# A change to a kernel

A Trainium2 kernel in Tile for eight cores. Each change is traced through the code before it is run; then its result is given, and at the end why.

## The inputs

From the reference program:

~~~python
kernel_name = 'mk_conv_preact_d1_conv_nchw64_r2_bae7de'
_drawn_inputs = setup_float32
def setup_float32(seed: int=0):
    np.random.seed(seed)
    _w = jnp.asarray
    def _rec_inputs():
        import jax
        import jax.numpy as jnp
        _gk = jax.random.key(0)
        x = -9.26e-05 + 0.9999 * jax.random.normal(jax.random.fold_in(_gk, 1), (16, 32, 96, 96), jnp.float32)
        return x
    x = _rec_inputs()
    def _L0_conv_setup():
        import jax, jax.numpy as jnp
        import numpy as np
        NUM_FEAT = 32
        N_EXPERTS = 7
        RES_SCALE = 1.0
        def _conv2d_same(x_nchw, w_oihw, b):
            y = jax.lax.conv_general_dilated(x_nchw, w_oihw, window_strides=(1, 1), padding='SAME', dimension_numbers=('NCHW', 'OIHW', 'NCHW'))
            return y + b[None, :, None, None]
        key = jax.random.key(0)
        ks = jax.random.split(key, 12)
        B, C, H, W = (16, NUM_FEAT, 96, 96)
        s = 0.05
        inp = {'x': jax.random.normal(ks[0], (B, C, H, W), jnp.float32), 'conv1_w': jax.random.normal(ks[1], (C, C, 3, 3), jnp.float32) * s, 'conv1_b': jax.random.normal(ks[2], (C,), jnp.float32) * s, 'conv2_w': jax.random.normal(ks[3], (C, C, 3, 3), jnp.float32) * s, 'conv2_b': jax.random.normal(ks[4], (C,), jnp.float32) * s, 'experts_w1': jax.random.normal(ks[5], (N_EXPERTS, C, C, 3, 3), jnp.float32) * s, 'experts_b1': jax.random.normal(ks[6], (N_EXPERTS, C), jnp.float32) * s, 'experts_w2': jax.random.normal(ks[7], (N_EXPERTS, C, C, 3, 3), jnp.float32) * s, 'experts_b2': jax.random.normal(ks[8], (N_EXPERTS, C), jnp.float32) * s, 'gate_w': jax.random.normal(ks[9], (N_EXPERTS, C), jnp.float32) * (1.0 / np.sqrt(C)), 'gate_b': jax.random.normal(ks[10], (N_EXPERTS,), jnp.float32) * 0.01}
        return inp
    _L0_conv_all = _L0_conv_setup()
    _L0_conv_in = {k: v for k, v in _L0_conv_all.items() if k in ('conv1_w', 'conv1_b', 'conv2_w', 'conv2_b', 'experts_w1', 'experts_b1', 'experts_w2', 'experts_b2', 'gate_w', 'gate_b')}
    del _L0_conv_all
    return {'x': x, 'L0_conv_conv1_w': _L0_conv_in['conv1_w'], 'L0_conv_conv1_b': _L0_conv_in['conv1_b'], 'L0_conv_conv2_w': _L0_conv_in['conv2_w'], 'L0_conv_conv2_b': _L0_conv_in['conv2_b'], 'L0_conv_experts_w1': _L0_conv_in['experts_w1'], 'L0_conv_experts_b1': _L0_conv_in['experts_b1'], 'L0_conv_experts_w2': _L0_conv_in['experts_w2'], 'L0_conv_experts_b2': _L0_conv_in['experts_b2'], 'L0_conv_gate_w': _L0_conv_in['gate_w'], 'L0_conv_gate_b': _L0_conv_in['gate_b']}
def setup_float32(seed=0):
    import zlib
    import numpy as np
    out = dict(_drawn_inputs(seed))
    spreads = {}
    factors = {'L0_conv_conv1_b': 3.598,
     'L0_conv_experts_b1': 8.0,
     'L0_conv_experts_b2': 5.905,
     'L0_conv_gate_w': 64.0,
     'L0_conv_gate_b': 36.976}
    for name, (base, spread) in spreads.items():
        noise = np.random.default_rng([zlib.crc32(name.encode()), seed]).standard_normal(out[name].shape)
        drawn = base * np.exp(spread * noise) if base else spread * noise
        out[name] = jnp.asarray(drawn.astype(out[name].dtype))
    for name, factor in factors.items():
        out[name] = (out[name] * factor).astype(out[name].dtype)
    return out
def setup_inputs():
    return {k: jnp.asarray(v).astype(jnp.bfloat16) for k, v in setup_float32(0).items()}
~~~

## The kernel

This version passes the check below.

~~~python
import numpy as np
from concourse import mybir
from concourse.libnrt import PhysicalAddress, get_dma_mask_from_physical, logical_to_physical_core_id
F32 = mybir.dt.float32
BF = mybir.dt.bfloat16
ACT = mybir.ActivationFunctionType
ALU = mybir.AluOpType
ET = mybir.EngineType
C, H, W = 32, 96, 96
HW = H * W
CHUNKS = ([4] * 6, [4] * 6)
FRAC = 1536 / 9216
NBN = 3
UNITS = {(0, k): [[0], [1], [2], [3]] for k in range(6)}
UNITS.update({(1, k): [[0], [1], [2], [3]] if k < 3 else [[0, 1], [2, 3]] for k in range(6)})
WP, C0 = 100, 2
T0 = 2
def input_shard_spec():
    return {"x": (("core_a", "core_b", "hbm"), None, None, None)}
def kernel(tc, ins, outs):
    nc = tc.nc
    x, out = ins["x"], outs[0]
    p = lambda k: ins["L0_conv_" + k]
    pp = np.arange(128)
    sel_np = (pp[:, None] // 4 == pp[None, :] % 32).astype(np.float32) * FRAC
    mk_np = np.zeros((128, 24), np.float32)
    for q in range(128):
        mk_np[q, q // 32] = 1.0
        mk_np[q, 8 + 4 + q // 32] = 1.0
        if q < 8:
            mk_np[q, 16 + q] = 1.0
    diag_np = (pp[:, None] % 32 == np.arange(32)[None, :]).astype(np.float32)
    ind_np = (pp[:, None] % 4 == np.arange(4)[None, :]).astype(np.float32) / FRAC
    consts_dram = nc.inline_tensor(np.concatenate([sel_np, mk_np, diag_np, ind_np], axis=1).astype(np.float32), name="selconst")
    import contextlib
    with contextlib.ExitStack() as es:
        cp = es.enter_context(tc.sbuf_pool(name="cp", bufs=1))
        ps1p = es.enter_context(tc.psum_pool(name="ps1p", bufs=4))
        ps2p = es.enter_context(tc.psum_pool(name="ps2p", bufs=2))
        psm = es.enter_context(tc.psum_pool(name="psm", bufs=1))
        order = [(s, k) for s in range(2) for k in range(len(CHUNKS[s]))]
        slots = {}
        for s, k in order:
            slots[s, k] = cp.tile([128, 8, CHUNKS[s][k] * W], BF, name=f"slot{s}_{k}")
        units = [(s, k, u) for s, k in order for u in UNITS.get((s, k), [[0, 1, 2, 3]])]
        cc = es.enter_context(
            tc.collective(
                replica_groups=[list(range(8))], shared_outs=[slots[o][:] for o in order], sems=len(units)
            )
        )
        manual = contextlib.ExitStack()
        manual.enter_context(tc.manual_schedule())
        F = [cp.tile([128, 24 * W], BF, name=f"F{s}") for s in range(2)]
        X4 = [cp.tile([128, 51, WP], BF, name=f"X4_{s}") for s in range(2)]
        Y4 = [cp.tile([128, 51, W], BF, name=f"Y4_{s}") for s in range(2)]
        def chunk_view(dram, s, k):
            r = CHUNKS[s][k]
            row0 = 4 * sum(CHUNKS[s][:k])
            return dram[:, row0 : row0 + 4 * r, :].rearrange("c (i r) w -> i c (r w)", i=4)
        def foff(s, k):
            return sum(CHUNKS[s][:k]) * W
        def load_F(s, a, b, eng):
            eng.dma_start(out=F[s][:, a:b], in_=x[s].rearrange("c (q h) w -> c q (h w)", q=4)[:, :, a:b])
        def load_X(s, lo, hi, eng, js=(0, 1)):
            v = x[s].rearrange("c (t j) w -> j c t w", j=2)
            for j in js:
                eng.dma_start(
                    out=X4[s][32 * j : 32 * j + 32, lo + T0 : hi + T0, C0 : C0 + W], in_=v[j, :, lo:hi, :]
                )
        def zero_pads(s):
            nc.vector.memset(X4[s][:, :, C0 - 1 : C0 + W + 1 : W + 1], 0.0)
            nc.vector.memset(X4[s][0:64, 0:2, C0 : C0 + W], 0.0)
            nc.vector.memset(X4[s][0:64, 50:51, C0 : C0 + W], 0.0)
            nc.vector.memset(X4[s][64:128, 0:1, C0 : C0 + W], 0.0)
            nc.vector.memset(X4[s][64:128, 49:51, C0 : C0 + W], 0.0)
        wraw = [cp.tile([128, 2, 288], BF, name=f"wraw{ci}") for ci in (1, 2)]
        we = [p(f"experts_w{ci}").rearrange("e o i h w -> (e o) (i h w)") for ci in (1, 2)]
        wb = [p(f"conv{ci}_w").rearrange("o i h w -> o (i h w)") for ci in (1, 2)]
        gb = cp.tile([128, 7], BF, name="gb")
        cst = cp.tile([128, 188], F32, name="cst")
        sel = cst[:, 0:128]
        diag = cst[:, 152:184]
        shuf = cp.tile([128, 128], BF, name="shuf")
        sel2 = cp.tile([128, 128], F32, name="sel2")
        bt = cp.tile([8, 2, 4, 32], BF, name="bt")
        load_F(0, 0, 512, nc.sync)
        load_F(0, 512, 1280, nc.sync)
        nc.sync.dma_start(out=gb[:], in_=p("gate_b")[:].rearrange("(o e) -> o e", o=1).broadcast_to([128, 7]))
        load_F(0, 1280, 1792, nc.sync)
        load_F(0, 1792, 2304, nc.sync)
        def load_wraw(ci, k, eng):
            if k == 0:
                eng.dma_start(out=wraw[ci][:, 0, :], in_=we[ci][0:128, :])
            else:
                eng.dma_start(out=wraw[ci][0:96, 1, :], in_=we[ci][128:224, :])
                eng.dma_start(out=wraw[ci][96:128, 1, :], in_=wb[ci])
        def load_bt(ci, eng):
            b = p(f"experts_b{ci + 1}").rearrange("e (u o) -> e u o", u=1)
            eng.dma_start(out=bt[0:7, ci], in_=b.broadcast_to([7, 4, 32]))
            b = p(f"conv{ci + 1}_b").rearrange("(e u o) -> e u o", e=1, u=1)
            eng.dma_start(out=bt[7:8, ci], in_=b.broadcast_to([1, 4, 32]))
        nc.gpsimd.dma_start(out=cst[:], in_=consts_dram[:])
        load_bt(0, nc.gpsimd)
        load_wraw(1, 1, nc.gpsimd)
        load_bt(1, nc.gpsimd)
        load_X(0, 0, 10, nc.sync, (0,))
        load_wraw(0, 0, nc.sync)
        load_X(0, 0, 10, nc.sync, (1,))
        load_wraw(0, 1, nc.sync)
        load_X(0, 10, 18, nc.sync, (0,))
        load_wraw(1, 0, nc.sync)
        load_X(0, 10, 18, nc.sync, (1,))
        load_X(0, 18, 34, nc.sync)
        load_X(0, 34, 48, nc.sync)
        load_F(1, 0, 1152, nc.sync)
        load_F(1, 1152, 2304, nc.sync)
        load_X(1, 0, 18, nc.sync, (0,))
        dum = cp.tile([128, 1], F32, name="dum")
        zw = cp.tile([128, 640], BF, name="zw")
        nc.vector.memset(dum[:], 1.0)
        nc.vector.memset(zw[:], 0.0)
        nc.scalar.activation(dum[:], dum[:], ACT.Exp)
        zero_pads(0)
        zero_pads(1)
        Dg = [cp.tile([128, 2, 32], BF, name=f"Dg{s}") for s in range(2)]
        for s in range(2):
            nc.vector.memset(Dg[s][:], 0.0)
        for s in range(2):
            nc.vector.memset(Y4[s][0:64, T0 - 1 : T0, :], 0.0)
            nc.vector.memset(Y4[s][64:128, T0 + 47 : T0 + 48, :], 0.0)
        warm_ps = ps2p.tile([128, 2, 256], F32, name="ps2")
        def warm(n):
            for _ in range(n):
                nc.tensor.matmul(warm_ps[:].rearrange("p a b -> p (a b)"), lhsT=zw[:, 512:640], rhs=zw[:, 0:512], start=True, stop=True)
        warm(10)
        nmax = cp.tile([128, 1], F32, name="nmax")
        ex = cp.tile([128, 8], F32, name="ex")
        esum = cp.tile([128, 1], F32, name="esum")
        rs = cp.tile([128, 1], F32, name="rs")
        gp = cp.tile([128, 2], F32, name="gp")
        g8 = cp.tile([128, 1], BF, name="g8")
        gjunk = cp.tile([128, 3, 8], F32, name="gjunk")
        GRb = [cp.tile([128, 32], BF, name=f"GRb{k}") for k in range(2)]
        ST = [dict() for _ in range(2)]
        def stats_dve(s, a, b):
            if "st" not in ST[s]:
                ST[s].update(st=cp.tile([128, NBN if s == 0 else 5, 6], F32, name=f"st{s}"), ns=0)
            nc.vector.bn_stats(out=ST[s]["st"][:, ST[s]["ns"], :], in_=F[s][:, a:b])
            ST[s]["ns"] += 1
        def stats_act(s, a, b, parts=(0, 1)):
            if "ac" not in ST[s]:
                ST[s]["ac"] = cp.tile([128, 2], F32, name=f"ac{s}")
            ac = ST[s]["ac"]
            junk = cp.tile([128, b - a], BF, name=f"junk{s}{parts[0]}")
            src = F[s][:, a:b]
            sc = 1.0 / (HW * FRAC)
            if 0 in parts:
                nc.scalar.activation(junk[:], src, ACT.Copy, scale=sc, accum_out=ac[:, 0:1])
            if 1 in parts:
                nc.scalar.activation(junk[:], src, ACT.Square, scale=float(np.sqrt(sc)), accum_out=ac[:, 1:2])
        def stats_aggr(s):
            mv = cp.tile([128, 2], F32, name=f"mv{s}")
            nc.vector.bn_aggr(out=mv[:], in_=ST[s]["st"][:].rearrange("p a b -> p (a b)"))
            ST[s]["mv"] = mv
        def stats_comb(s):
            mv = ST[s]["mv"]
            nc.vector.scalar_tensor_tensor(
                out=mv[:, 1:2], in0=mv[:, 0:1], scalar=mv[:, 0:1], in1=mv[:, 1:2], op0=ALU.mult, op1=ALU.add
            )
        def stats_mm_act(s):
            sps = psm.tile([128, 512], F32, name="bps")
            nc.tensor.matmul(sps[:, 0:2], lhsT=sel, rhs=ST[s]["ac"][:], start=True, stop=False)
            ST[s]["sps"] = sps
        def stats_mm(s):
            if "sps" not in ST[s]:
                ST[s]["sps"] = psm.tile([128, 512], F32, name="bps")
            nc.tensor.matmul(ST[s]["sps"][:, 0:2], lhsT=sel2[:] if s else sel, rhs=ST[s]["mv"][:], start=(s == 1), stop=True)
        def stats_var(s):
            sps = ST[s]["sps"]
            ms = cp.tile([128, 1], F32, name=f"ms{s}")
            var = cp.tile([128, 1], F32, name=f"var{s}")
            r = cp.tile([128, 1], F32, name=f"r{s}")
            mh = cp.tile([128, 2], BF, name=f"mh{s}")
            nc.vector.tensor_scalar(
                out=var[:], in0=sps[:, 0:1], scalar1=sps[:, 0:1], scalar2=1e-5, op0=ALU.mult, op1=ALU.subtract
            )
            nc.vector.tensor_copy(ms[:], sps[:, 0:1])
            nc.vector.tensor_scalar(
                out=var[:], in0=sps[:, 1:2], scalar1=var[:], scalar2=1e-5, op0=ALU.subtract, op1=ALU.max
            )
            nc.vector.tensor_scalar(out=mh[:, 0:1], in0=ms[:], scalar1=-1.0, scalar2=None, op0=ALU.mult)
            nc.vector.reciprocal(var[:], var[:])
            nc.vector.scalar_tensor_tensor(
                out=mh[:, 1:2], in0=ms[:], scalar=-1.0, in1=mh[:, 0:1], op0=ALU.mult, op1=ALU.subtract
            )
            ST[s].update(ms=ms, r=r, mh=mh, var=var)
        def stats_sqrt(s):
            nc.scalar.activation(ST[s]["r"][:], ST[s]["var"][:], ACT.Sqrt)
        def pad(s, which, eng):
            m = ST[s]["ms"]
            if which == "cols":
                v, z, ps = X4[s][:, :, C0 - 1 : C0 + W + 1 : W + 1], zw[:, 0:102].rearrange("p (a b) -> p a b", b=2), slice(0, 128)
            else:
                ps, t = {"top0": (slice(0, 64), 1), "top1": (slice(64, 128), 0), "bot0": (slice(0, 64), 50),
                         "bot1": (slice(64, 128), 49)}[which]
                v, z = X4[s][ps, t, C0 : C0 + W], zw[ps, 0:W]
            if eng is nc.scalar:
                nc.scalar.activation(v, z, ACT.Identity, bias=m[ps, :])
            else:
                eng.tensor_scalar(out=v, in0=z, scalar1=m[ps, :], scalar2=None, op0=ALU.add)
        def copy_half(s, lo, hi, eng=nc.vector):
            (eng.copy if eng is nc.scalar else eng.tensor_copy)(
                X4[s][64:128, lo + T0 - 1 : hi + T0 - 1, C0 : C0 + W], X4[s][0:64, lo + T0 : hi + T0, C0 : C0 + W]
            )
        wps = psm.tile([128, 512], F32, name="wps")
        def mix(ci, wacc):
            wv = wraw[ci][:].rearrange("p k (i a) -> p k a i", a=9)
            wacc = wacc.rearrange("p (d j o) -> p d j o", d=3, j=2)
            for g, j in ((3, 0), (0, 1)):
                nc.tensor.matmul(
                    wacc[32 * g : 32 * g + 32, :, j, :], lhsT=zw[:, 0:32], rhs=zw[:, 0:96], start=True, stop=True
                )
            for step in range(12):
                for g in range(4):
                    steps = [(j, d, k) for j in range(2) if 0 <= g - j <= 2 for d in range(3) for k in range(2)]
                    if step >= len(steps):
                        continue
                    j, d, k = steps[step]
                    nc.tensor.matmul(
                        wacc[32 * g : 32 * g + 32, d, j, :], lhsT=wv[:, k, (g - j) * 3 + d, :], rhs=GRb[k][:],
                        start=(k == 0), stop=(k == 1),
                    )
        W1 = [cp.tile([128, 3, 2, 32], BF, name=f"W1_{s}") for s in range(2)]
        W2 = cp.tile([128, 3, 2, 32], BF, name="W2")
        W1f = cp.tile([128, 192], F32, name="W1f")
        def scale_w1(s):
            dst = W1[s][:].rearrange("p a b c -> p (a b c)")
            if s:
                nc.vector.tensor_scalar(out=dst, in0=W1f[:], scalar1=ST[s]["r"][:], scalar2=None, op0=ALU.mult)
            else:
                nc.scalar.activation(dst, wps[:, 0:192], ACT.Copy, scale=ST[s]["r"][:])
        kb = cp.tile([128, 2], F32, name="kb")
        def kbias_mm(ci):
            nc.tensor.matmul(
                ST[0]["bps"][:, 4 + ci : 5 + ci], lhsT=bt[:, ci].rearrange("e g o -> e (g o)"), rhs=g8[0:8, :],
                start=True, stop=True, skip_group_check=True,
            )
        O = {o: slots[o][:, 0, :] for o in order}
        def bias1_mm(s):
            mh = ST[s]["mh"]
            ps = ST[s]["bps"]
            for di in range(3):
                for g in range(4):
                    nc.tensor.matmul(
                        ps[32 * g : 32 * g + 32, 2:4], lhsT=W1[s][:, di, 0, :], rhs=mh[:], start=(di == 0),
                        stop=(di == 2), skip_group_check=True,
                    )
        def bias1(s):
            b1 = cp.tile([128, 1], F32, name=f"b1_{s}")
            ps = ST[s]["bps"]
            nc.vector.tensor_scalar(
                out=b1[:], in0=ps[:, 2:3], scalar1=ps[:, 3:4], scalar2=kb[:, 0:1] if s else ps[:, 4:5], op0=ALU.add,
                op1=ALU.add,
            )
            ST[s]["b1"] = b1
        def residual_r1(s):
            r1 = cp.tile([128, 1], F32, name=f"r1_{s}")
            nc.vector.tensor_scalar(out=r1[:], in0=ST[s]["r"][:], scalar1=1.0, scalar2=None, op0=ALU.add)
            ST[s]["r1"] = r1
        def residual_diag(s, j):
            q = slice(32 * j, 32 * j + 32)
            nc.vector.tensor_scalar(
                out=Dg[s][q, j, :], in0=diag[q, :], scalar1=ST[s]["r1"][q, :], scalar2=None, op0=ALU.mult
            )
        def residual_coef(s):
            residual_r1(s)
            residual_diag(s, 0)
            residual_diag(s, 1)
        def residual_be(s):
            be = cp.tile([128, 1], F32, name=f"be_{s}")
            nc.vector.scalar_tensor_tensor(
                out=be[:], in0=ST[s]["ms"][:, 0:1], scalar=ST[s]["r"][:], in1=kb[:, 1:2] if s else ST[s]["bps"][:, 5:6],
                op0=ALU.mult, op1=ALU.subtract,
            )
            ST[s]["be"] = be
        def residual_neg(s):
            be = ST[s]["be"]
            nc.vector.tensor_scalar(out=be[:], in0=be[:], scalar1=-1.0, scalar2=None, op0=ALU.mult)
        def residual_bias(s):
            residual_be(s)
            residual_neg(s)
        G1 = [(1, -1), (0, 0), (1, 0), (0, 1)]
        DX = [(1, slice(0, 96), slice(0, 96)), (0, slice(1, 96), slice(0, 95)), (2, slice(0, 95), slice(1, 96))]
        def conv1_mm(s, t, n):
            ps = ps1p.tile([128, 512], F32, name="ps1")
            acc = ps[:, 0 : n * W].rearrange("p (n w) -> p n w", w=W)
            for d in range(3):
                for g, (j, sh) in enumerate(G1):
                    a = t + sh + T0
                    nc.tensor.matmul(
                        acc[32 * g : 32 * g + 32], lhsT=W1[s][:, d, j, :],
                        rhs=X4[s][:, a : a + n, C0 - 1 + d : C0 - 1 + d + W],
                        start=(d == 0), stop=(d == 2), skip_group_check=True,
                    )
            return ps
        def evac1(s, ps, t, n, eng, pa=0, pb=128, skip=0):
            n -= skip
            dst = Y4[s][pa:pb, t + skip + T0 : t + skip + n + T0, :].rearrange("p n w -> p (n w)")
            src = ps[pa:pb, skip * W : (skip + n) * W]
            b1 = ST[s]["b1"][pa:pb, :]
            if eng is nc.scalar:
                nc.scalar.activation(dst, src, ACT.Relu, bias=b1)
            else:
                nc.vector.tensor_scalar(out=dst, in0=src, scalar1=b1, scalar2=0.0, op0=ALU.add, op1=ALU.max)
        def half_mm(s, t, na, nb, split=0, pss=None):
            pss = pss or [ps1p.tile([128, 512], F32, name="ps1") for _ in range(2 if split else 1)]
            for d in range(3):
                for g in range(4):
                    j, sh = G1[g % 2]
                    n = (na, nb)[g // 2]
                    a = t + (na if g >= 2 else 0) + sh + T0
                    nc.tensor.matmul(
                        pss[split * (g // 2)][32 * g : 32 * g + 32, 0 : n * W].rearrange("p (n w) -> p n w", w=W),
                        lhsT=W1[s][:, d, j, :], rhs=X4[s][:, a : a + n, C0 - 1 + d : C0 - 1 + d + W],
                        start=(d == 0), stop=(d == 2), skip_group_check=True,
                    )
            return s, t, na, nb, pss, split
        def half_evac(hp, parts=(0, 1)):
            s, t, na, nb, pss, split = hp
            for h, n, a in ((0, na, t), (1, nb, t + na)):
                if h not in parts:
                    continue
                q = slice(64 * h, 64 * h + 64)
                dst = Y4[s][0:64, a + T0 : a + T0 + n, :].rearrange("p n w -> p (n w)")
                src, b1 = pss[split * h][q, 0 : n * W], ST[s]["b1"][q, :]
                if split and h:
                    nc.vector.tensor_scalar(out=dst, in0=src, scalar1=b1, scalar2=0.0, op0=ALU.add, op1=ALU.max)
                else:
                    nc.scalar.activation(dst, src, ACT.Relu, bias=b1)
        def half_dup(hp, part=None):
            s, t, na, nb = hp[:4]
            n = na + nb
            if part is not None:
                t, n = ((t, na), (t + na, nb))[part]
            nc.vector.tensor_copy(Y4[s][64:128, t + T0 - 1 : t + T0 - 1 + n, :], Y4[s][0:64, t + T0 : t + T0 + n, :])
        def conv2_mm(s, k, tiles=(None, None)):
            n = CHUNKS[s][k] // 2
            tb = 2 * sum(CHUNKS[s][:k])
            pss = []
            for par, (j, sh) in enumerate([(1, -1), (0, 0)]):
                ps = tiles[par] or ps2p.tile([128, 2, 256], F32, name="ps2")
                acc = ps[:, 0, 0 : n * W].rearrange("p (n w) -> p n w", w=W)
                for di, (d, oc, ic) in enumerate(DX):
                    for i in range(4):
                        a = tb + i * n + sh + T0
                        nc.tensor.matmul(
                            acc[32 * i : 32 * i + 32, :, oc], lhsT=W2[:, d, j, :], rhs=Y4[s][:, a : a + n, ic],
                            start=(di == 0), stop=False, skip_group_check=True,
                        )
                for i in range(4):
                    a = tb + i * n + T0
                    nc.tensor.matmul(
                        acc[32 * i : 32 * i + 32, :, :], lhsT=Dg[s][:, par, :],
                        rhs=X4[s][:, a : a + n, C0 : C0 + W], start=False, stop=True, skip_group_check=True,
                    )
                pss.append(ps)
            return pss
        def conv2_add(s, k, pss):
            n = CHUNKS[s][k] // 2
            dst = O[s, k].rearrange("p (n b w) -> p b n w", b=2, w=W)
            for par in range(2):
                src = pss[par][:, 0, 0 : n * W].rearrange("p (n w) -> p n w", w=W)
                be = ST[s]["be"]
                if par:
                    nc.scalar.activation(dst[:, par], src, ACT.Identity, bias=be[:])
                else:
                    nc.vector.tensor_scalar(out=dst[:, par], in0=src, scalar1=be[:], scalar2=None, op0=ALU.add)
        def conv2_pairs(s, k, i0, pss=None):
            n = CHUNKS[s][k] // 2
            tb = 2 * sum(CHUNKS[s][:k])
            pss = pss or [ps2p.tile([128, 2, 256], F32, name="ps2") for _ in range(2)]
            accs = [
                [pss[par][64 * par + 32 * e : 64 * par + 32 * e + 32, 0, 0 : n * W].rearrange("p (n w) -> p n w", w=W)
                 for e in range(2)] for par in range(2)
            ]
            for di, (d, oc, ic) in enumerate(DX):
                for par, (j, sh) in enumerate([(1, -1), (0, 0)]):
                    for e in range(2):
                        a = tb + (i0 + e) * n + sh + T0
                        nc.tensor.matmul(
                            accs[par][e][:, :, oc], lhsT=W2[:, d, j, :], rhs=Y4[s][:, a : a + n, ic],
                            start=(di == 0), stop=False, skip_group_check=True,
                        )
            for par in range(2):
                for e in range(2):
                    a = tb + (i0 + e) * n + T0
                    nc.tensor.matmul(
                        accs[par][e], lhsT=Dg[s][:, par, :], rhs=X4[s][:, a : a + n, C0 : C0 + W], start=False,
                        stop=True, skip_group_check=True,
                    )
            return pss
        def conv2_pairs_add(s, k, i0, pss, act=(1,)):
            n = CHUNKS[s][k] // 2
            dst = O[s, k][32 * i0 : 32 * i0 + 64].rearrange("p (n b w) -> p b n w", b=2, w=W)
            for par in range(2):
                q = slice(64 * par, 64 * par + 64)
                src = pss[par][q, 0, 0 : n * W].rearrange("p (n w) -> p n w", w=W)
                if par in act:
                    nc.scalar.activation(dst[:, par], src, ACT.Identity, bias=ST[s]["be"][q, :])
                else:
                    nc.vector.tensor_scalar(out=dst[:, par], in0=src, scalar1=ST[s]["be"][q, :], scalar2=None, op0=ALU.add)
        def make_shuf():
            nc.gpsimd.tensor_tensor(
                out=shuf[:].rearrange("p (q m) -> p q m", q=4), in0=sel.rearrange("p (q m) -> p q m", q=4),
                in1=cst[:, 184:188].rearrange("p (q u) -> p q u", u=1).broadcast_to([128, 4, 32]), op=ALU.mult,
            )
        def shuffle(s, t, eng):
            ps = ps1p.tile([128, 512], F32, name="ps1")
            fv = F[s][:].rearrange("p (h w) -> p h w", w=W)
            nt = min(4, H // 2 - t)
            for g in range(4):
                rows = [2 * (t + e) + g for e in range(nt)]
                for q in sorted({r // 24 for r in rows if r < H}):
                    es_ = [e for e in range(nt) if rows[e] // 24 == q and rows[e] < H]
                    h0, n = rows[es_[0]] % 24, len(es_)
                    nc.tensor.matmul(
                        ps[32 * g : 32 * g + 32, es_[0] * W : (es_[0] + n) * W].rearrange("p (n w) -> p n w", w=W),
                        lhsT=shuf[:, 32 * q : 32 * q + 32], rhs=fv[:, h0 : h0 + 2 * n - 1 : 2, :],
                        start=True, stop=True, skip_group_check=True,
                    )
            last = t + nt == H // 2
            parts = [(slice(0, 64), nt), (slice(64, 128), nt - 1)] if last else [(slice(0, 128), nt)]
            for q, n in parts:
                dst = X4[s][q, t + T0 : t + T0 + n, C0 : C0 + W]
                src = ps[q, 0 : n * W].rearrange("p (n w) -> p n w", w=W)
                if eng is nc.scalar:
                    nc.scalar.activation(dst, src, ACT.Copy)
                else:
                    nc.vector.tensor_copy(dst, src)
        def gate_col(k):
            nc.vector.scalar_tensor_tensor(
                out=gjunk[:, k], in0=ex[:], scalar=rs[:], in1=cst[:, 128 + 8 * k : 136 + 8 * k], op0=ALU.mult,
                op1=ALU.mult, accum_out=gp[:, k : k + 1] if k < 2 else g8[:],
            )
        def gate_diag(k):
            nc.vector.tensor_scalar(out=GRb[k][:], in0=diag, scalar1=gp[:, k : k + 1], scalar2=None, op0=ALU.mult)
        stats_dve(0, 0, 512)
        stats_act(0, 512, 1280, (0,))
        nc.vector.tensor_reduce(out=nmax[:], in_=gb[:], axis=mybir.AxisListType.X, op=ALU.max, negate=True)
        nc.scalar.activation(ex[:, 0:7], gb[:], ACT.Exp, bias=nmax[:], accum_out=esum[:])
        stats_act(0, 512, 1280, (1,))
        nc.scalar.activation(dum[:], dum[:], ACT.Sqrt)
        stats_dve(0, 1280, 1792)
        stats_dve(0, 1792, 2304)
        stats_mm_act(0)
        warm(1)
        nc.vector.reciprocal(rs[:], esum[:])
        nc.vector.tensor_copy(ex[:, 7:8], esum[:])
        stats_aggr(0)
        stats_comb(0)
        stats_mm(0)
        gate_col(0)
        gate_col(1)
        gate_diag(0)
        gate_diag(1)
        gate_col(2)
        mix(0, wps[:, 0:192])
        copy_half(0, 0, 10, nc.gpsimd)
        stats_var(0)
        pad(0, "cols", nc.vector)
        pad(0, "top1", nc.scalar)
        stats_sqrt(0)
        scale_w1(0)
        nc.gpsimd.tensor_scalar(out=sel2[:], in0=sel, scalar1=0.25 / FRAC, scalar2=None, op0=ALU.mult)
        make_shuf()
        copy_half(0, 18, 34, nc.gpsimd)
        nc.gpsimd.memset(X4[1][32:64, T0 : T0 + 1, C0 : C0 + 1], 0.0)
        ST[0]["bps"] = ST[0]["sps"]
        kbias_mm(0)
        BN = (0, 512, 1024, 1536, 2048, 2304)
        def bn(lo, hi):
            for b in range(lo, hi):
                stats_dve(1, BN[b], BN[b + 1])
        pad(0, "top0", nc.vector)
        residual_coef(0)
        w2ps = ps1p.tile([128, 512], F32, name="ps1")
        mix(1, w2ps[:, 0:192])
        nc.scalar.activation(W2[:].rearrange("p a b c -> p (a b c)"), w2ps[:, 0:192], ACT.Copy)
        bias1_mm(0)
        hA = conv1_mm(0, 0, 2)
        hB = conv1_mm(0, 2, 2)
        hm = conv1_mm(0, -1, 1)
        bias1(0)
        p4 = conv1_mm(0, 4, 2)
        kbias_mm(1)
        evac1(0, hA, 0, 2, nc.scalar)
        evac1(0, hm, -1, 1, nc.scalar, 64, 128)
        evac1(0, hB, 2, 2, nc.vector)
        evac1(0, p4, 4, 2, nc.scalar)
        copy_half(0, 10, 18)
        residual_bias(0)
        nc.vector.tensor_copy(kb[:], ST[0]["bps"][:, 4:6])
        p6 = conv1_mm(0, 6, 2)
        c0a = conv2_pairs(0, 0, 0)
        nc.scalar.activation(W1f[:], wps[:, 0:192], ACT.Copy)
        evac1(0, p6, 6, 2, nc.scalar)
        conv2_pairs_add(0, 0, 0, c0a)
        load_X(1, 0, 18, nc.sync, (1,))
        wps2 = wps[:].rearrange("p (a b) -> p a b", a=2)
        def spare():
            return [wps2, ps1p.tile([128, 2, 256], F32, name="ps1")]
        hp8 = half_mm(0, 8, 3, 2, 1)
        half_evac(hp8)
        c0b = conv2_pairs(0, 0, 2, spare())
        p12 = conv1_mm(0, 12, 4)
        conv2_pairs_add(0, 0, 2, c0b, (0,))
        half_dup(hp8)
        bn(0, 1)
        pad(0, "bot0", nc.scalar)
        evac1(0, p12, 12, 4, nc.scalar)
        c1a = conv2_pairs(0, 1, 0)
        p16 = conv1_mm(0, 16, 4)
        conv2_pairs_add(0, 1, 0, c1a)
        pad(0, "bot1", nc.scalar)
        c1b = conv2_pairs(0, 1, 2, spare())
        evac1(0, p16, 16, 4, nc.scalar)
        bn(1, 2)
        conv2_pairs_add(0, 1, 2, c1b)
        p20 = conv1_mm(0, 20, 4)
        evac1(0, p20, 20, 4, nc.scalar)
        c2a = conv2_pairs(0, 2, 0)
        copy_half(0, 34, 48)
        copy_half(1, 10, 18)
        p24 = conv1_mm(0, 24, 4)
        conv2_pairs_add(0, 2, 0, c2a)
        evac1(0, p24, 24, 4, nc.scalar)
        c2b = conv2_pairs(0, 2, 2, spare())
        bn(2, 3)
        p28 = conv1_mm(0, 28, 4)
        conv2_pairs_add(0, 2, 2, c2b)
        evac1(0, p28, 28, 4, nc.scalar)
        c3a = conv2_pairs(0, 3, 0)
        bn(3, 5)
        p32 = conv1_mm(0, 32, 4)
        conv2_pairs_add(0, 3, 0, c3a)
        evac1(0, p32, 32, 4, nc.scalar)
        c3b = conv2_pairs(0, 3, 2, spare())
        stats_aggr(1)
        stats_comb(1)
        conv2_pairs_add(0, 3, 2, c3b)
        p36 = conv1_mm(0, 36, 4)
        evac1(0, p36, 36, 4, nc.scalar)
        copy_half(1, 0, 10)
        c4a = conv2_pairs(0, 4, 0)
        stats_mm(1)
        hp40 = half_mm(0, 40, 4, 4, 1)
        stats_var(1)
        conv2_pairs_add(0, 4, 0, c4a, (0, 1))
        stats_sqrt(1)
        half_evac(hp40)
        c4b = conv2_pairs(0, 4, 2, spare())
        scale_w1(1)
        half_dup(hp40)
        conv2_pairs_add(0, 4, 2, c4b, (0, 1))
        pad(1, "top0", nc.scalar)
        shuffle(1, 18, nc.scalar)
        ST[1]["bps"] = ST[1]["sps"]
        bias1_mm(1)
        c5a = conv2_pairs(0, 5, 0)
        pad(1, "top1", nc.vector)
        pad(1, "cols", nc.vector)
        bias1(1)
        hp0 = half_mm(1, 0, 3, 2, 1)
        residual_r1(1)
        residual_be(1)
        conv2_pairs_add(0, 5, 0, c5a)
        c5b = conv2_pairs(0, 5, 2, spare())
        hp5 = half_mm(1, 5, 2, 2)
        residual_diag(1, 0)
        residual_diag(1, 1)
        residual_neg(1)
        half_evac(hp0)
        conv2_pairs_add(0, 5, 2, c5b)
        half_dup(hp0)
        half_evac(hp5)
        def wide():
            return [ps2p.tile([128, 2, 256], F32, name="ps2")[:].rearrange("p a b -> p (a b)") for _ in range(2)]
        hp9 = half_mm(1, 9, 4, 4, 1, wide())
        c6a = conv2_pairs(1, 0, 0, spare())
        copy_half(1, 18, 19)
        half_evac(hp9)
        half_dup(hp5)
        conv2_pairs_add(1, 0, 0, c6a)
        shuffle(1, 22, nc.scalar)
        shuffle(1, 26, nc.scalar)
        ps1_pair = lambda: [ps1p.tile([128, 2, 256], F32, name="ps1") for _ in range(2)]
        c6b = conv2_pairs(1, 0, 2, ps1_pair())
        half_dup(hp9)
        conv2_pairs_add(1, 0, 2, c6b)
        shuffle(1, 30, nc.scalar)
        hp17 = half_mm(1, 17, 4, 4, 1, wide())
        half_evac(hp17)
        c7a = conv2_pairs(1, 1, 0, spare())
        c7b = conv2_pairs(1, 1, 2, ps1_pair())
        conv2_pairs_add(1, 1, 0, c7a)
        half_dup(hp17)
        conv2_pairs_add(1, 1, 2, c7b)
        hp25 = half_mm(1, 25, 4, 4, 1, wide())
        half_evac(hp25)
        shuffle(1, 34, nc.scalar)
        conv2_add(1, 2, conv2_mm(1, 2, spare()))
        shuffle(1, 38, nc.scalar)
        half_dup(hp25)
        c9 = conv2_mm(1, 3, spare())
        shuffle(1, 42, nc.scalar)
        shuffle(1, 46, nc.scalar)
        pad(1, "bot0", nc.vector)
        pad(1, "bot1", nc.vector)
        hp33 = half_mm(1, 33, 4, 4, 1, wide())
        conv2_add(1, 3, c9)
        half_evac(hp33)
        hp41 = half_mm(1, 41, 4, 3, 1)
        half_dup(hp33)
        c10 = conv2_mm(1, 4, spare())
        half_evac(hp41)
        half_dup(hp41)
        conv2_add(1, 4, c10)
        conv2_add(1, 5, conv2_mm(1, 5))
        manual.close()
        for arm in tc.SwitchCoreId([ET.Pool, ET.SP]):
            rank = arm.logical % 8
            base = arm.logical - rank
            phys = lambda rr: logical_to_physical_core_id(base + rr, arm.node_id_4)
            if rank == 0:
                inc = sum(bin(get_dma_mask_from_physical(phys(rr), phys(0))).count("1") for rr in range(1, 8))
                cc.wait_entry_barrier(synchronizes=[slots[order[0]][:, 1:8, :]])
                r = CHUNKS[0][0]
                nc.sync.dma_start(
                    out=out[0][:, 0 : 2 * r, :].rearrange("c (i r) w -> i c (r w)", i=2), in_=O[0, 0][0:64]
                )
                for n, (s, k, il) in enumerate(units):
                    first = 1 if (s, k) == (0, 0) and il[0] < 2 else 0
                    cc.wait_inc(cc.sems[n], inc, acquire=[slots[s, k][32 * il[0] : 32 * il[-1] + 32, 1:8, :]])
                    r = CHUNKS[s][k]
                    row0 = 4 * sum(CHUNKS[s][:k])
                    ov = out.rearrange("(q v) c h w -> v c q (h w)", v=2)[s]
                    for i in il:
                        f0 = (row0 + i * r) * W
                        nc.sync.dma_start(
                            out=ov[:, first:8, f0 : f0 + r * W], in_=slots[s, k][32 * i : 32 * i + 32, first:8, :]
                        )
            else:
                dst = PhysicalAddress.from_phys(phys(0) % 128)
                mask = get_dma_mask_from_physical(phys(rank), phys(0))
                for n, (s, k, il) in enumerate(units):
                    q = slice(32 * il[0], 32 * il[-1] + 32)
                    cc.remote_dma(
                        slots[s, k][q, rank, :], O[s, k][q], remote_sem=cc.sems[n], pid=dst.pnc,
                        routing_id=dst.rid, dma_engine_mask=mask,
                    )
~~~

## The check

Each version is built for the chip and then run in the instruction-level simulator with its race detector on. The run must end, and the outputs must be finite and agree with the reference within bounds. A version can fail by a data race, a semaphore race, a deadlock, NaN or inf, wrong values, a read of memory that it has not written, or a refusal by the build. The simulator fills memory that was never written with NaN and refuses most reads of bytes that still belong to an earlier tile. Tile gives a tile its slot at its first write; tiles of one tag take their slots in the order in which the code first writes them, while other ready work may be reordered; a deadlock over slots is found when the kernel is built.

## Change 1, to the kernel above

~~~diff
--- before.py
+++ after.py
@@ -12,7 +12,7 @@
 FRAC = 1536 / 9216
 NBN = 3
 UNITS = {(0, k): [[0], [1], [2], [3]] for k in range(6)}
-UNITS.update({(1, k): [[0], [1], [2], [3]] if k < 3 else [[0, 1], [2, 3]] for k in range(6)})
+UNITS.update({(1, k): [[0], [1], [2], [3]] if k < 3 else [[0, 1], [2, 3]] if k == 4 else [[0, 1, 2, 3]] for k in range(6)})
 WP, C0 = 100, 2
 T0 = 2
 def input_shard_spec():
@@ -85,7 +85,6 @@
         bt = cp.tile([8, 2, 4, 32], BF, name="bt")
         load_F(0, 0, 512, nc.sync)
         load_F(0, 512, 1280, nc.sync)
-        nc.sync.dma_start(out=gb[:], in_=p("gate_b")[:].rearrange("(o e) -> o e", o=1).broadcast_to([128, 7]))
         load_F(0, 1280, 1792, nc.sync)
         load_F(0, 1792, 2304, nc.sync)
         def load_wraw(ci, k, eng):
@@ -99,10 +98,10 @@
             eng.dma_start(out=bt[0:7, ci], in_=b.broadcast_to([7, 4, 32]))
             b = p(f"conv{ci + 1}_b").rearrange("(e u o) -> e u o", e=1, u=1)
             eng.dma_start(out=bt[7:8, ci], in_=b.broadcast_to([1, 4, 32]))
+        nc.gpsimd.dma_start(out=gb[:], in_=p("gate_b")[:].rearrange("(o e) -> o e", o=1).broadcast_to([128, 7]))
         nc.gpsimd.dma_start(out=cst[:], in_=consts_dram[:])
         load_bt(0, nc.gpsimd)
         load_wraw(1, 1, nc.gpsimd)
-        load_bt(1, nc.gpsimd)
         load_X(0, 0, 10, nc.sync, (0,))
         load_wraw(0, 0, nc.sync)
         load_X(0, 0, 10, nc.sync, (1,))
@@ -111,6 +110,7 @@
         load_wraw(1, 0, nc.sync)
         load_X(0, 10, 18, nc.sync, (1,))
         load_X(0, 18, 34, nc.sync)
+        load_bt(1, nc.sync)
         load_X(0, 34, 48, nc.sync)
         load_F(1, 0, 1152, nc.sync)
         load_F(1, 1152, 2304, nc.sync)
@@ -446,18 +446,18 @@
             nc.vector.tensor_scalar(out=GRb[k][:], in0=diag, scalar1=gp[:, k : k + 1], scalar2=None, op0=ALU.mult)
         stats_dve(0, 0, 512)
         stats_act(0, 512, 1280, (0,))
-        nc.vector.tensor_reduce(out=nmax[:], in_=gb[:], axis=mybir.AxisListType.X, op=ALU.max, negate=True)
         nc.scalar.activation(ex[:, 0:7], gb[:], ACT.Exp, bias=nmax[:], accum_out=esum[:])
         stats_act(0, 512, 1280, (1,))
         nc.scalar.activation(dum[:], dum[:], ACT.Sqrt)
         stats_dve(0, 1280, 1792)
+        nc.vector.tensor_reduce(out=nmax[:], in_=gb[:], axis=mybir.AxisListType.X, op=ALU.max, negate=True)
         stats_dve(0, 1792, 2304)
         stats_mm_act(0)
         warm(1)
+        stats_aggr(0)
         nc.vector.reciprocal(rs[:], esum[:])
+        stats_comb(0)
         nc.vector.tensor_copy(ex[:, 7:8], esum[:])
-        stats_aggr(0)
-        stats_comb(0)
         stats_mm(0)
         gate_col(0)
         gate_col(1)
@@ -611,9 +611,9 @@
         conv2_add(1, 2, conv2_mm(1, 2, spare()))
         shuffle(1, 38, nc.scalar)
         half_dup(hp25)
-        c9 = conv2_mm(1, 3, spare())
         shuffle(1, 42, nc.scalar)
         shuffle(1, 46, nc.scalar)
+        c9 = conv2_mm(1, 3, spare())
         pad(1, "bot0", nc.vector)
         pad(1, "bot1", nc.vector)
         hp33 = half_mm(1, 33, 4, 4, 1, wide())
@@ -623,8 +623,8 @@
         half_dup(hp33)
         c10 = conv2_mm(1, 4, spare())
         half_evac(hp41)
+        conv2_add(1, 4, c10)
         half_dup(hp41)
-        conv2_add(1, 4, c10)
         conv2_add(1, 5, conv2_mm(1, 5))
         manual.close()
         for arm in tc.SwitchCoreId([ET.Pool, ET.SP]):
~~~

### Trace

1. Hunks in order.
 - `UNITS`: for s=1, k=3 and k=5 become `[[0, 1, 2, 3]]` and k=4 stays two pairs. This touches `units`, `sems`, waits and remote copies.
 - The `gb` load leaves `nc.sync` for `nc.gpsimd`, ahead of `cst`.
 - `load_bt(1, ...)` moves from gpsimd to sync, after `load_X(0, 18, 34, ...)`.
 - The `tensor_reduce` into `nmax` moves below the Exp, the Square, the Sqrt and `stats_dve(0, 1280, 1792)`.
 - `stats_aggr`/`stats_comb` interleave with the reciprocal and the copy of `esum`.
 - `c9 = conv2_mm(1, 3, spare())` moves below `shuffle` 42 and 46 (tags ps1, buffer `wps`).
 - `conv2_add(1, 4, c10)` moves above `half_dup(hp41)`.

2. Units. Before: 24 for s=0, 12 for s=1 k<3, 6 for k 3..5, total 42. After: 24 + 12 + 1 + 2 + 1 = 40. `sems=len(units)` follows. Sender and rank 0 enumerate the same list. For a four-index unit, q = slice(0, 128) on both source and destination, and the acquire is `[0:128, 1:8, :]`. The inner loop `for i in il` still stores all four blocks. Each semaphore is still incremented once by each of seven senders, so `inc` stays right. The count agrees.

3. `gb` on gpsimd. Is it written before its readers? The DMA line precedes both the Exp and the reduce in the code, and `gb` has no other writer. Its dependency is tracked as before; source and destination shapes are unchanged, with no cast. Closed.

4. `load_bt(1)` on sync. Its reader is `kbias_mm(1)`, after `p4 = conv1_mm(0, 4, 2)`, much later in the text. Writer before reader, same bytes `bt[0:8, 1]`; bf16 to bf16, so no cast is demanded of the hardware descriptor path. Closed.

5. The reduce. Who writes `nmax` before its first read? `nmax = cp.tile([128, 1], F32, name="nmax")` allocates only, and no memset follows; `dum` and `zw` are the ones cleared. The printed sequence is now `stats_act(0, 512, 1280, (0,))`, then `nc.scalar.activation(ex[:, 0:7], gb[:], ACT.Exp, bias=nmax[:], accum_out=esum[:])`, then three more calls, then `nc.vector.tensor_reduce(out=nmax[:], ...)`. The only writer of `nmax` comes after its only reader.

6. Could tracking put the reduce first anyway? Dependencies follow the code's access history: the Exp finds no earlier write of `nmax`, so it gets no read-after-write edge. The reduce finds an earlier reader and gets a write-after-read edge, which forces it after the Exp. The block is inside `tc.manual_schedule()`. So on every schedule the Exp reads four bytes on each of 128 partitions that nothing has written, through a tile that has not even had a first write to give it a slot. The ScalarE page of the Trainium skill gives ACTIVATE as func(scale * in + bias), so the bias enters every element. Filled memory would give NaN in `ex` and `esum`, then in `rs`, `gp`, `GRb` and both weight sets. The read itself comes before that spread.

7. Stats reorder. `stats_aggr(0)` needs the three `st` columns (0, 1, 2), all written by then; `stats_comb(0)` needs `mv`. The `rs` and `ex[:, 7:8]` writes still precede `gate_col(0)`. No operand changes.

8. `c9`. It reads Y4 around rows 23..32 for tb = 24, n = 2, i 0..3; `half_dup(hp25)` has covered 25..32, and earlier dups the rest. `spare()` takes `wps2`, last read by `conv2_add(1, 2, ...)`, plus one ps1 tile. The shuffles' ps1 tiles are evacuated inside `shuffle`. The c9 tile is released by `conv2_add(1, 3, c9)` before hp41's two ps1 tiles. At most four slots turn in order with no cycle.

9. `conv2_add(1, 4, c10)` reads c10's two PSUM tiles and writes O[1, 4]; `half_dup(hp41)` copies Y4 rows 41..47. The bytes are disjoint, and conv2 for k=5 still follows both.

10. Ranking. The unit regrouping, the queue moves and the conv2 moves close by steps 2 to 4 and 7 to 9. Step 5 stands, certain on every schedule and early in the kernel: `nmax` is read before it is ever written. The forecast is a read of unwritten memory; NaN in the gate is its consequence if the read were let through, and an objection at build time is a lesser possibility.

Verdict before the run: it reads memory that it has not written, or goes out of bounds (chance of passing: 2 in 100).

### Result

The version read memory that it had not written, or went out of bounds.

~~~text
concourse.bass_interp.WorkerFailure: Worker process crashed during simulation: 1 (exit code 1), 2 (exit code 1), 3 (exit code 1), 4 (exit code 1), 5 (exit code 1), 6 (exit code 1), 7 (exit code 1), 8 (exit code 1)
Worker 1 raised RuntimeError: Attempt to read data for sbuf tensor nmax_197 (id: 35) accessed memory that's uninitialized
(The other workers' errors are in this exception's `raised`, and on stderr.)
~~~

## Trying a fix

Step 5 found this fault. The message's `nmax_197` (sbuf, id 35) is the tile `nmax`, read as `bias=nmax[:]` by the Exp into `ex[:, 0:7]` while its only writer, the `tensor_reduce`, now stands three calls later. A repair must put that write back ahead of the Exp.

~~~diff
--- before.py
+++ after.py
@@ -447,9 +447,9 @@
         stats_dve(0, 0, 512)
         stats_act(0, 512, 1280, (0,))
+        nc.vector.tensor_reduce(out=nmax[:], in_=gb[:], axis=mybir.AxisListType.X, op=ALU.max, negate=True)
         nc.scalar.activation(ex[:, 0:7], gb[:], ACT.Exp, bias=nmax[:], accum_out=esum[:])
         stats_act(0, 512, 1280, (1,))
         nc.scalar.activation(dum[:], dum[:], ACT.Sqrt)
         stats_dve(0, 1280, 1792)
-        nc.vector.tensor_reduce(out=nmax[:], in_=gb[:], axis=mybir.AxisListType.X, op=ALU.max, negate=True)
         stats_dve(0, 1792, 2304)
         stats_mm_act(0)
~~~

With the reduce ahead of the Exp, `nmax` is written from the loaded `gb` before its one read, and the Exp waits for it. No count or space changes. The risk is a second fault that the crash hid: the 40 units with 128-partition sends for k 3 and 5, `load_bt(1)` on the sync queue, or the moved `c9` and `conv2_add(1, 4, c10)`. Operands and slot order there recount cleanly, so a pass is likely. Chance of passing: 88 in 100.

The patched version passed the check.

The run confirms that the restored order removes the read of unwritten memory and that the other hunks pass together; none was tested alone, and the patched version was not run on a chip. The patch cures the fault and gives up the reduce's place behind `stats_dve(0, 1280, 1792)`. Moving the Exp below the reduce is another place to mend. The cause's "three calls later" is off by one: three calls stand between them.

## Why change 1 failed

The deciding rule is that dependencies follow the order of accesses in the code, so a writer placed after its reader only gains a wait on that reader. Before change 1 the `tensor_reduce` stood directly above the Exp, and the read-after-write edge between them protected the bias.

On a chip the bias would be stale bytes. A moderate finite value cancels, since `esum` carries the same factor into `rs` and `ex[:, 7:8]`; a NaN or a large value would spoil the gate.

The trace in hindsight. Steps 5 and 6 decided it, and both hold in their conclusions.

Step 2 has one false statement, "incremented once by each of seven senders". Each sender makes one `remote_dma` per unit, and `inc` sums the set bits of each sender's mask, `.count("1")`, over rr 1 to 7. Its conclusion holds, because the regrouping leaves one copy per sender per unit. The totals 42 and 40 recount correctly. Step 5 also says that "`dum` and `zw` are the ones cleared", which is false: `nc.vector.memset(dum[:], 1.0)` fills `dum` with ones, and `Dg`, the pads of `X4` and rows of `Y4` are cleared as well as `zw`. None of those writes touches `nmax`.

The result settles step 10's doubt about the build: simulation had begun. No second fault showed. The patched version keeps the unit grouping, the queue moves, the interleaving of `stats_aggr(0)` and `stats_comb(0)`, and the conv2 moves of change 1, and its pass agrees with steps 2 to 4 and 7 to 9 for these together.

To carry over. When a change moves an instruction down past others, on its own engine or another, check that each operand those others read still has its intended writer ahead of them in the code, scalar operands such as `bias=` included. Dependency tracking keeps the written order and will not restore a producer placed after its reader.
